# A change to a kernel

A Trainium2 kernel in raw Bass. Each change is traced through the code before it is run; then its result is given, and at the end why.

## The inputs

From the reference program:

~~~python
kernel_name = 'mk_conv_seq_d1_conv_nchw512_7d1596'
_drawn_inputs = setup_inputs
def setup_inputs(seed: int = 0):
    np.random.seed(seed)
    _w = jnp.asarray
    def _rec_inputs():
        import jax
        import jax.numpy as jnp
        _gk = jax.random.key(seed)
        x = 7.22e-05 + 1 * jax.random.normal(jax.random.fold_in(_gk, 1), (16, 512, 32, 32), jnp.float32)
        return x
    x = _rec_inputs()
    def _L0_conv_setup():
        import jax, jax.numpy as jnp
        import numpy as np
        B, C, H, W = (16, 512, 32, 32)
        GROUPS = 32
        EPS = 1e-05
        def _group_norm(x, w, b):
            Bs, Cs, Hs, Ws = x.shape
            xg = x.reshape(Bs, GROUPS, Cs // GROUPS, Hs, Ws)
            mean = xg.mean(axis=(2, 3, 4), keepdims=True)
            var = xg.var(axis=(2, 3, 4), keepdims=True)
            xn = (xg - mean) * jax.lax.rsqrt(var + EPS)
            xn = xn.reshape(Bs, Cs, Hs, Ws)
            return xn * w[None, :, None, None] + b[None, :, None, None]
        key = jax.random.key(seed)
        ks = jax.random.split(key, 7)
        s = 1.0 / np.sqrt(C)
        return {'x': jax.random.normal(ks[0], (B, C, H, W), dtype=jnp.float32), 'gn_w': jnp.ones((C,), dtype=jnp.float32), 'gn_b': jnp.zeros((C,), dtype=jnp.float32), 'qkv_w': jax.random.normal(ks[1], (3 * C, C), dtype=jnp.float32) * s, 'qkv_b': jnp.zeros((3 * C,), dtype=jnp.float32), 'proj_w': jax.random.normal(ks[2], (C, C), dtype=jnp.float32) * s, 'proj_b': jnp.zeros((C,), dtype=jnp.float32)}
    _L0_conv_all = _L0_conv_setup()
    _L0_conv_in = {k: v for k, v in _L0_conv_all.items() if k in ('gn_w', 'gn_b', 'qkv_w', 'qkv_b', 'proj_w', 'proj_b', )}
    del _L0_conv_all
    return {
        "x": x,
        "L0_conv_gn_w": _L0_conv_in["gn_w"],
        "L0_conv_gn_b": _L0_conv_in["gn_b"],
        "L0_conv_qkv_w": _L0_conv_in["qkv_w"],
        "L0_conv_qkv_b": _L0_conv_in["qkv_b"],
        "L0_conv_proj_w": _L0_conv_in["proj_w"],
        "L0_conv_proj_b": _L0_conv_in["proj_b"],
    }
def setup_inputs(seed=0):
    import zlib
    import numpy as np
    out = dict(_drawn_inputs(seed))
    spreads = {'L0_conv_gn_w': (1.0, 0.6),
     'L0_conv_gn_b': (0.0, 0.1),
     'L0_conv_qkv_b': (0.0, 0.1),
     'L0_conv_proj_b': (0.0, 0.1)}
    factors = {}
    for name, (base, spread) in spreads.items():
        noise = np.random.default_rng([zlib.crc32(name.encode()), seed]).standard_normal(out[name].shape)
        drawn = base * np.exp(spread * noise) if base else spread * noise
        out[name] = jnp.asarray(drawn.astype(out[name].dtype))
    for name, factor in factors.items():
        out[name] = (out[name] * factor).astype(out[name].dtype)
    return out
~~~

## The kernel

This version passes the check below. Parts that the changes do not touch are left out, as marked.

~~~python
from contextlib import ExitStack
import concourse.bass as bass
from concourse import mybir
P = 128
GROUPS = 32
EPS = 1e-5
ALU = mybir.AluOpType
ACT = mybir.ActivationFunctionType
F32 = mybir.dt.float32
F32R = mybir.dt.float32r
I32 = mybir.dt.int32
AX_X = mybir.AxisListType.X
RMAX = bass.bass_isa.ReduceOp.max
RADD = bass.bass_isa.ReduceOp.add
P1, P2, P3, P4, P5, P6, P7 = range(7)
def at(b, per_batch, k):
    return b * per_batch + k
def wait(eng, sem, value):
    if isinstance(value, int) and value <= 0:
        return
    eng.wait_ge(sem, value)
def group_norm_attention(nc, x, gn_w, gn_b, qkv_w, qkv_b, projT, proj_b, out):
    B, C, H, W = x.shape
    N = H * W
    CT = C // P
    NT = N // P
    CH = 512
    HC = C // 2
    GS = C // GROUPS
    SCALE = float(C) ** -0.5
    BANKS = 8
# ... lines 32 to 40 left out
    GH_ORDER = [(0, P1), (0, P7), (0, P6), (0, P2), (0, P4), (1, P1), (0, P3), (1, P7),
                (1, P2), (0, P5), (1, P6), (1, P4), (1, P3), (1, P5)]
    GH_AT = {sp: i + 1 for i, sp in enumerate(GH_ORDER)}
    GSUM_ORDER = [(0, P6), (0, P4), (0, P5), (1, P6), (1, P4), (1, P5)]
    GSUM_AT = {sp: i + 1 for i, sp in enumerate(GSUM_ORDER)}
    S_ORDER = [(0, P1), (0, P7), (0, P2), (1, P1), (0, P6), (1, P2), (1, P7), (1, P6), (0, P5), (1, P5),
# ... lines 47 to 55 stand in the diff
               (0, P4), (1, P4), (0, P3), (1, P3)]
    VN = 2 * len(V_ORDER)
    V_MM = {(r, *ip): r * len(V_ORDER) + k + 1 for r in range(2) for k, ip in enumerate(V_ORDER)}
    V_PARTS = [("c11", 0), ("c11", 1), ("c12", 0), ("c12", 1), ("low", 0), ("low", 1),
               ("c11", 2), ("c11", 3), ("c12", 2), ("c12", 3), ("low", 2), ("low", 3)]
# ... lines 61 to 63 left out
    V_AT = {p: i + 1 for i, p in enumerate(V_LOWER)}
    Q = NT // 2
    STATS = 2 * CT + 14
    SQ = 32
# ... lines 68 to 73 stand in the diff
        def sem(name):
            return ctx.enter_context(nc.semaphore(name))
        ps = ctx.enter_context(nc.psum_tensor("ps", [P, BANKS, CH], F32))
        with ExitStack() as early:
            wm_hi = early.enter_context(nc.sbuf_tensor("wm_hi", [P, 7, 2, HC], F32R))
            wm_lo = early.enter_context(nc.sbuf_tensor("wm_lo", [P, 7, 2, HC], F32R))
# ... lines 80 to 94 left out
        xs_a = sb("xs_a", [P, 2, N])
        with ExitStack() as early:
            st = early.enter_context(nc.sbuf_tensor("st", [P, NT, 2, CH], F32))
        pt_lo = sb("pt_lo", [P, NT, 2, CH], F32R)
        xs_b = sb("xs_b", [P, 2, N])
# ... lines 100 to 112 stand in the diff
        bn4 = bn[:, :, :, :].rearrange("p j a (s v) -> p j (a s) v", v=3)
        dmean, dsq, dvar = (sb(n, [P, CT, SUBS]) for n in ("dmean", "dsq", "dvar"))
        rstd, newt, c15 = (sb(n, [P, CT]) for n in ("rstd", "newt", "c15"))
        ha, hm, hb = (sb(n, [P, CT]) for n in ("ha", "hm", "hb"))
        few = sb("few", [P, 2, CH // P])
# ... lines 118 to 120 left out
        x0a_in, x0b_in, small_in = sem("x0a_in"), sem("x0b_in"), sem("small_in")
        xa_in, xa_copy_in, xb_in = sem("xa_in"), sem("xa_copy_in"), sem("xb_in")
        w_in = [[sem(f"w_in{k}{t}") for t in range(CT)] for k in range(4)]
        consts, changed = sem("consts"), sem("changed")
        ws_hid, ws_lod, ws_lod_pool = sem("ws_hid"), sem("ws_lod"), sem("ws_lod_pool")
        wp_mm = sem("wp_mm")
# ... lines 127 to 135 stand in the diff
        g_hid, g_lod = sem("g_hid"), sem("g_lod")
        s_mm, s_seed, s_ev, s_add = sem("s_mm"), sem("s_seed"), sem("s_ev"), sem("s_add")
        s_out7 = sem("s_out7")
        maxed, max_all, shifted, exped = sem("maxed"), sem("max_all"), sem("shifted"), sem("exped")
        p_hid, p_lod, summed, sum_all, inverse = (sem(n) for n in ("p_hid", "p_lod", "summed", "sum_all", "inverse"))
        spread, few_inv, few_out = sem("spread"), sem("few_inv"), sem("few_out")
        v_mm, v_hid, v_lod = sem("v_mm"), sem("v_hid"), sem("v_lod")
        pv_kept_hi = sem("pv_kept_hi")
        v_seed, v_out7, v_add = sem("v_seed"), sem("v_out7"), sem("v_add")
        o_mm, o_ev = sem("o_mm"), sem("o_ev")
        res0_in, res1_in, fin = sem("res0_in"), sem("res1_in"), sem("fin")
        scaled, done = sem("scaled"), sem("done")
        stored = [sem(f"stored{k}") for k in range(2)]
        last_in = sem("last_in")
        pool_at = sem("pool_at")
# ... lines 151 to 186 left out
        def channel_stats(dve, b, part):
            j, half = divmod(part, 2)
            first = isinstance(b, int) and b == 0
# ... lines 190 to 197 left out
            src = xs_tile(j)[:, half * CH:(half + 1) * CH] if first or j >= 2 else ob[:, part, :]
            nc.vector.bn_stats(bn[:, j, half, :], src).then_inc(stat, 1)
        def over_groups(dve, b, k, out, scale, offset):
# ... lines 201 to 205 left out
            nc.vector.tensor_scalar(group_t[:, :].rearrange("p (g s) -> p g s", s=GS),
                                    gsum[:, :].unsqueeze(2).broadcast_to([P, SQ // GS, GS]),
                                    scale, offset, ALU.mult, ALU.add).then_inc(stat, 1)
            dve.wait_ge(stat, at(b, STATS, k + 3))
            nc.vector.transpose(out[:, :], group_t[:, :]).then_inc(stat, 1)
        def group_means(dve, b):
            k = 2 * CT
            if isinstance(b, int) and b == 0:
                dve.wait_ge(consts, 2)
            dve.wait_ge(stat, at(b, STATS, k))
            nc.vector.reduce_sum(chan[:, 0:CT], bn4[:, :, :, 1], AX_X).then_inc(stat, 1)
            over_groups(dve, b, k + 1, group, 1.0 / (GS * SUBS), 0.0)
            k += 5
            dve.wait_ge(stat, at(b, STATS, k))
            nc.vector.tensor_tensor(dmean[:, :, :], bn4[:, :, :, 1],
                                    gmean.unsqueeze(2).broadcast_to([P, CT, SUBS]),
                                    ALU.subtract).then_inc(stat, 1)
            dve.wait_ge(stat, at(b, STATS, k + 1))
            nc.vector.tensor_tensor(dsq[:, :, :], dmean[:, :, :], dmean[:, :, :], ALU.mult).then_inc(stat, 1)
            dve.wait_ge(stat, at(b, STATS, k + 2))
            nc.vector.scalar_tensor_tensor(out=dvar[:, :, :], in0=bn4[:, :, :, 2], scalar=SUBS / N,
                                           in1=dsq[:, :, :], op0=ALU.mult, op1=ALU.add).then_inc(stat, 1)
            dve.wait_ge(stat, at(b, STATS, k + 3))
            nc.vector.reduce_sum(chan[:, 0:CT], dvar[:, :, :], AX_X).then_inc(stat, 1)
        def group_variances(dve, b):
            over_groups(dve, b, STATS - 5, group_v, 0.5 / (GS * SUBS), 0.5 * EPS)
# ... lines 232 to 240 stand in the diff
                nc.gpsimd.tensor_tensor(newt[:, :], newt[:, :], vhalf, ALU.mult).then_inc(coef, 1)
                pool.wait_ge(coef, at(b, COEFS, k + 2))
                nc.gpsimd.tensor_tensor(newt[:, :], c15[:, :], newt[:, :], ALU.subtract).then_inc(coef, 1)
                pool.wait_ge(coef, at(b, COEFS, k + 3))
                nc.gpsimd.tensor_tensor(rstd[:, :], rstd[:, :], newt[:, :], ALU.mult).then_inc(coef, 1)
                pool.wait_ge(coef, at(b, COEFS, k + 4))
                k += 4
            nc.gpsimd.tensor_tensor(ha[:, :], rstd[:, :], gnw[:, :], ALU.mult).then_inc(coef, 1)
            pool.wait_ge(coef, at(b, COEFS, k + 1))
            nc.gpsimd.tensor_tensor(hm[:, :], gmean, ha[:, :], ALU.mult).then_inc(coef, 1)
            pool.wait_ge(coef, at(b, COEFS, k + 2))
# ... lines 252 to 294 stand in the diff
            h_lo_half(dve, b, P2)
            h_lo_half(dve, b, P6)
            h_lo_half(dve, b, P4)
            h_s4(dve, b)
            h_lo_half(dve, b, P7)
            h_lo_half(dve, b, P3)
        def product(bank, lhs, rhs, first, last, seeded=False, cs=slice(0, CH)):
            (lh, ll), (rh, rl) = lhs, rhs
            nc.tensor.matmul(ps[:, bank, cs], lh, rh, start=first, stop=False, skip_group_check=seeded)
            nc.tensor.matmul(ps[:, bank, cs], lh, rl, start=False, stop=False, skip_group_check=seeded)
            return nc.tensor.matmul(ps[:, bank, cs], ll, rh, start=False, stop=last, skip_group_check=seeded)
        WQ, WK, WV, WPT = range(4)
# ... lines 307 to 313 stand in the diff
        pk_raw = [res[:, 2:4, :], ob[:, 2:4, :]]
        PB11, PB12 = pk_raw[0][:, :, 0:HC], pk_raw[0][:, :, HC:C]
        PB21, PB22 = pk_raw[1][:, :, 0:HC], pk_raw[1][:, :, HC:C]
        pk_lo = {P1: PB11, P2: PB21, P3: PB22, P6: PB12, P5: quarter(xs_b[:, 1, 0:CH]),
                 P7: quarter(xs_b[:, 1, CH:N]), P4: quarter(tot[:, 1, :])}
        pk_hi = {P1: ob[:, 0:2, 0:HC], P6: ob[:, 0:2, HC:C], P2: res[:, 0:2, 0:HC], P3: res[:, 0:2, HC:C],
                 P5: quarter(xs_b[:, 0, 0:CH]), P7: quarter(xs_b[:, 0, CH:N]), P4: quarter(tot[:, 0, :])}
        PV_KEPT = len(PV_ORDER) * 16
        PV_FROM = [ps[:, 4:6, :], ps[:, 6:8, :]]
        wsum = [ob[:, k, :].rearrange("p (t c) -> p t c", t=2) for k in range(CT)]
        W11, W12 = ps[:, 0:2, 0:HC], ps[:, 0:2, HC:C]
# ... lines 325 to 367 stand in the diff
                nc.scalar.activation(WS_HI[pair][:, i, t, :], RAW[pair][:, i, t, :], ACT.Copy).then_inc(ws_hid, 1)
        def weight_lo(eng, lod, pair, t):
            for i in range(2):
# ... lines 371 to 442 stand in the diff
            for part in range(2 * CT):
# ... lines 444 to 479 stand in the diff
                    pe.wait_ge(pv_raw, 2)
                if p == P5 and not first:
                    pe.wait_ge(o_ev, at(b, 2 * CT, O_EV[4 * s + 2] - 2 * CT))
                if p in (P6, P2):
# ... lines 484 to 489 left out
                js = slice(s * P, (s + 1) * P)
                for t in range(2):
                    mm = product(g_bank(s, what), (wm_hi[:, p, t, js], wm_lo[:, p, t, js]),
                                 (h_hi[:, p, t, :], h_lo[:, p, t, :]), p in (P1, P5) and t == 0,
                                 t == 1, seeded=True)
                mm.then_inc(g_mm, 1)
            def s_product(r, i, p):
# ... lines 497 to 518 left out
                for t in range(2):
                    mm = product(s_bank(i, what), (h_hi[:, p, t, ms], h_lo[:, p, t, ms]),
# ... lines 521 to 523 left out
            def v_product(r, i, p):
# ... lines 525 to 545 left out
                for t in range(2):
                    mm = product(s_bank(i, what), (h_hi[:, p, t, ms], h_lo[:, p, t, ms]),
# ... lines 548 to 560 left out
            def outputs(ch):
                for m in range(NT):
# ... lines 563 to 565 left out
                    for j in (0, 3, 2, 1):
                        js = slice(j * P, (j + 1) * P)
                        if m == 0:
                            bank_left(ch, j)
                        mm = product(4 * ch + j, (v_hi[:, m, js], v_lo[:, m, js]),
                                     (pt_hi[:, m, :], pt_lo[:, m, ch, :]), m == 0, m == NT - 1)
                    mm.then_inc(o_mm, 1)
            def outputs_by_tile():
                for half in range(2):
                    for j in range(CT):
                        js = slice(j * P, (j + 1) * P)
                        if half == 0:
                            bank_left(1, j)
                        for m in range(half * NT // 2, (half + 1) * NT // 2):
                            if j == 0:
                                pe.wait_ge(p_lod, at(b, 2 * Q, Q + m // 2 + 1))
                            mm = product(4 + j, (v_hi[:, m, js], v_lo[:, m, js]),
                                         (pt_hi[:, m, :], pt_lo[:, m, 1, :]), m == 0, m == NT - 1)
                        if half == 1:
                            mm.then_inc(o_mm, NT // CT)
# ... lines 586 to 593 stand in the diff
            for r in range(2):
                for i, p in V_ORDER:
                    v_product(r, i, p)
            outputs(0)
            if nxt is not None:
# ... lines 599 to 601 left out
        def act_batch(act, b, nxt, before):
            def pv_hi_half(p):
                nc.scalar.activation(pk_hi[p].bitcast(F32R), pk_lo[p], ACT.Copy).then_inc(pv_hid, 1)
            def g_seed_u(s):
                act.wait_ge(g_mm, at(b, GN, G_AT[s, P1]))
                if before is not None:
                    act.wait_ge(o_ev, at(b, 2 * CT, O_EV[4 * s + 1] - 2 * CT))
                nc.scalar.activation(ps[:, g_bank(s, "u"), :], ps[:, g_bank(s, "a"), :],
                                     ACT.Copy).then_inc(g_seed, 1)
            def g_seed_y(s):
# ... lines 612 to 614 left out
                nc.scalar.activation(ps[:, g_bank(s, "y"), :], ps[:, g_bank(s, "u"), :],
                                     ACT.Copy).then_inc(g_seed, 1)
            def g_p5_out(s):
                act.wait_ge(g_mm, at(b, GN, G_AT[s, P5]))
                nc.scalar.activation(G_P5[s], ps[:, g_bank(s, "r"), :], ACT.Copy).then_inc(g_p5, 1)
# ... lines 620 to 622 left out
            def g_hi_half(s, p):
                if p in (P4, P5, P6):
                    act.wait_ge(g_sum, at(b, 6, GSUM_AT[s, p]))
                else:
                    act.wait_ge(g_mm, at(b, GN, G_AT[s, {P1: P2, P2: P3, P3: P7, P7: P4}[p]]))
                off = g_offset(s, p)
                if off is None:
                    nc.scalar.activation(g_hi[:, p, s, :], g_from(s, p), ACT.Copy).then_inc(g_hid, 1)
                else:
                    nc.scalar.activation(g_hi[:, p, s, :], g_from(s, p), ACT.Identity, bias=off).then_inc(g_hid, 1)
# ... lines 633 to 674 left out
            def v_p7(r, i):
                act.wait_ge(v_mm, at(b, VN, V_MM[r, i, P7]))
# ... lines 677 to 682 left out
                nc.scalar.activation(res[:, 2 * r + i, 0:HC], ps[:, s_bank(i, "e"), 0:HC],
                                     ACT.Copy).then_inc(v_out7, 1)
            def v_hi_half(part, s):
                if part == "low":
                    act.wait_ge(v_add, at(b, 8, 4 * (s // 2) + 2 + s % 2 + 1))
                else:
                    act.wait_ge(v_mm, at(b, VN, V_MM[s // 2, s % 2, P2 if part == "c11" else P3]))
                src, (m, cs) = v_part(part, s)
                nc.scalar.activation(v_hi[:, m, cs], src, ACT.Copy).then_inc(v_hid, 1)
            def exponentials(ch, q):
                act.wait_ge(shifted, at(b, 2 * Q, ch * Q + q + 1))
                ms = slice(2 * q, 2 * q + 2)
                nc.scalar.activation(st[:, ms, ch, :], st[:, ms, ch, :], ACT.Exp, scale=SCALE).then_inc(exped, 1)
            def p_hi_half(ch, q):
                act.wait_ge(exped, at(b, 2 * Q, ch * Q + q + 1))
                if ch == 1:
                    act.wait_ge(o_mm, at(b, 2 * NT, 2 * q + 2))
                ms = slice(2 * q, 2 * q + 2)
# ... lines 701 to 727 stand in the diff
            g_hi_half(0, P2)
            g_hi_half(0, P4)
            g_b11_out(1)
            g_hi_half(1, P1)
            g_hi_half(0, P3)
            g_hi_half(1, P7)
            g_hi_half(1, P2)
            g_hi_half(0, P5)
            g_hi_half(1, P6)
# ... lines 737 to 746 stand in the diff
            s_seed_y(0, 1)
            if before is None:
                act.wait_ge(pv_sum, 4)
                for p in PV_ORDER[3:]:
                    pv_hi_half(p)
# ... lines 752 to 798 left out
            if nxt is not None:
                for j in range(CT):
                    normalize(act, nxt, j)
            p_hi_half(1, 1)
            exponentials(1, 2)
            exponentials(1, 3)
# ... lines 805 to 814 stand in the diff
                dve.wait_ge(g_mm, at(b, GN, G_AT[s, P6]))
                dve.wait_ge(g_p5, at(b, 2, s + 1))
                nc.vector.tensor_tensor(ps[:, g_bank(s, "u"), :], ps[:, g_bank(s, "u"), :], G_P5[s],
                                        ALU.add).then_inc(g_u4, 1)
            def g_t2(s):
                dve.wait_ge(g_mm, at(b, GN, G_AT[s, P4]))
                dve.wait_ge(g_b11, at(b, 2, s + 1))
                nc.vector.tensor_tensor(G_SUMS[s, P6], ps[:, g_bank(s, "r"), :], G_B11[s],
                                        ALU.add).then_inc(g_sum, 1)
            def g_t4(s):
                dve.wait_ge(g_mm, at(b, GN, G_AT[s, P3]))
                dve.wait_ge(g_sum, at(b, 6, GSUM_AT[s, P6]))
                nc.vector.tensor_tensor(G_SUMS[s, P4], ps[:, g_bank(s, "u"), :], G_SUMS[s, P6],
                                        ALU.subtract).then_inc(g_sum, 1)
            def g_t1(s):
                dve.wait_ge(g_mm, at(b, GN, G_AT[s, P7]))
                dve.wait_ge(g_sum, at(b, 6, GSUM_AT[s, P6]))
                nc.vector.tensor_tensor(G_SUMS[s, P5], ps[:, g_bank(s, "y"), :], G_SUMS[s, P6],
                                        ALU.subtract).then_inc(g_sum, 1)
            def g_lo_half(s, p):
                dve.wait_ge(g_hid, at(b, 14, GH_AT[s, p]))
                off = g_offset(s, p)
                if off is None:
                    nc.vector.tensor_tensor(g_lo[:, p, s, :], g_from(s, p), g_hi[:, p, s, :].bitcast(F32),
                                            ALU.subtract).then_inc(g_lod, 1)
# ... lines 840 to 928 left out
            def v_c21(r, i):
                dve.wait_ge(v_mm, at(b, VN, V_MM[r, i, P4]))
                low = res[:, 2 * r + i, :]
                nc.vector.tensor_tensor(low[:, 0:HC], ps[:, s_bank(i, "y"), 0:HC], low[:, 0:HC],
                                        ALU.add).then_inc(v_add, 1)
            def v_lo_half(part, s):
                dve.wait_ge(v_hid, at(b, VPN, V_HI_AT[part, s]))
                src, (m, cs) = v_part(part, s)
                nc.vector.tensor_tensor(v_lo[:, m, cs], src, v_hi[:, m, cs].bitcast(F32),
                                        ALU.subtract).then_inc(v_lod, 1)
            def last_tile(ch, j, k):
                nc.vector.tensor_tensor(ps[:, 4 * ch + j, :], ps[:, 4 * ch + j, :], tot[:, ch, :],
                                        ALU.mult).then_inc(scaled, 1)
                dve.wait_ge(scaled, k + 1)
                to = res[:, j, :] if ch == 0 else ob_tile(1, j)
                nc.vector.scalar_tensor_tensor(out=to, in0=ps[:, 4 * ch + j, :], scalar=obias[:, j:j + 1],
                                               in1=to, op0=ALU.add, op1=ALU.add).then_inc(done, 1)
# ... lines 946 to 951 left out
            if before is not None:
                for j in O_ORDER:
                    divided(1, j)
            g_u4_sum(0)
# ... lines 956 to 963 stand in the diff
            g_u4_sum(1)
            g_lo_half(0, P6)
            g_lo_half(0, P2)
            g_t4(0)
            g_lo_half(0, P4)
# ... lines 969 to 976 stand in the diff
            g_lo_half(0, P5)
            g_lo_half(1, P6)
            g_t4(1)
            g_lo_half(1, P4)
            g_lo_half(1, P3)
            g_t1(1)
            g_lo_half(1, P5)
            if before is not None:
# ... lines 985 to 990 stand in the diff
                running_max(0, 0, 1)
            s_c22(0, 0)
            s_c22(0, 1)
            if before is None:
# ... lines 995 to 1071 left out
            running_sum(1, 1)
            p_lo_half(1, 1)
            running_sum(1, 2)
            running_sum(1, 3)
# ... lines 1076 to 1082 stand in the diff
                for j in range(CT):
                    divided(0, j)
            inverted(1)
            if nxt is not None:
# ... lines 1087 to 1090 left out
        def pool_batch(pool, b, nxt, before):
            def max_over_partitions(ch):
                if before is None and ch == 0:
                    pool.wait_ge(changed, 1)
# ... lines 1095 to 1098 left out
                nc.gpsimd.partition_all_reduce(tot[:, ch, :], acc[:, ch, :], P, RMAX).then_inc(max_all, 1)
            def sum_over_partitions(ch):
                pool.wait_ge(summed, at(b, 2 * (NT - 1), (ch + 1) * (NT - 1)))
                pool.sem_inc(pool_at, 1)
                nc.gpsimd.partition_all_reduce(tot[:, ch, :], acc[:, ch, :], P, RADD).then_inc(sum_all, 1)
# ... lines 1104 to 1120 left out
        def sp_batch(sp, b, nxt, before):
            lo, hi = slice(0, CH), slice(CH, N)
# ... lines 1123 to 1179 left out
        def _(sp):
# ... lines 1181 to 1185 left out
        def _(pool):
# ... lines 1187 to 1189 left out
        def _(pe):
# ... lines 1191 to 1193 left out
        def _(act):
# ... lines 1195 to 1197 left out
        def _(dve):
# ... lines 1199 to 1218 left out
~~~

## The check

Each version is built for the chip and then run in the instruction-level simulator with its race detector on. The run must end, and the outputs must be finite and agree with the reference within bounds. A version can fail by a data race, a semaphore race, a deadlock, NaN or inf, wrong values, a read of memory that it has not written, or a refusal by the build. The simulator fills memory that was never written with NaN and refuses most reads of bytes that still belong to an earlier tile.

## Change 1, to the kernel above

~~~diff
--- before.py
+++ after.py
@@ -47,9 +47,13 @@
                (0, P4), (1, P4), (0, P3), (1, P3)]
     SN = 2 * len(S_ORDER)
     S_AT = {(r, *ip): r * len(S_ORDER) + k + 1 for r in range(2) for k, ip in enumerate(S_ORDER)}
-    H_ORDER = [P1, P5, P2, P6, P4, P7, P3]
-    H_AT = {p: i + 1 for i, p in enumerate(H_ORDER)}
-    HN = len(H_ORDER)
+    H_ORDERS = [P1, P5, P6, P2, P4, P3, P7], [P1, P5, P2, P6, P4, P7, P3]
+    HSUM_ORDERS = [P5, P6, P3, P7], [P5, P7, P6, P3]
+    HN = len(H_ORDERS[0])
+    def h_at(b, p):
+        return at(b, HN, H_ORDERS[not (isinstance(b, int) and b == 0)].index(p) + 1)
+    def hsum_at(b, p):
+        return at(b, 4, HSUM_ORDERS[not (isinstance(b, int) and b == 0)].index(p) + 1)
     O_ORDER = [0, 2, 1, 3]
     O_EV = {**{j: j + 1 for j in range(CT)}, **{CT + j: CT + k + 1 for k, j in enumerate(O_ORDER)}}
     V_ORDER = [(0, P1), (1, P1), (0, P7), (0, P6), (1, P7), (1, P6), (0, P2), (1, P2), (0, P5), (1, P5),
@@ -68,6 +72,7 @@
     SUBS = 4
     NEWTON = 3
     COEFS = 4 * NEWTON + 3
+    FIRST_COEFS = 3 * NEWTON + 3
     with ExitStack() as ctx:
         def sb(name, shape, dt=F32):
             return ctx.enter_context(nc.sbuf_tensor(name, shape, dt))
@@ -100,13 +105,13 @@
         ob = sb("ob", [P, CT, CH])
         res = sb("res", [P, CT, CH])
         acc, tot = sb("acc", [P, 2, CH]), sb("tot", [P, 2, CH])
-        ident = sb("ident", [P, P])
+        ones = sb("ones", [P, P])
         chan, chan_t, group_t, group = (sb(n, [P, SQ]) for n in ("chan", "chan_t", "group_t", "group"))
         group_v, gsum = sb("group_v", [P, SQ]), sb("gsum", [P, SQ // GS])
         gmean, vhalf = group[:, 0:CT], group_v[:, 0:CT]
         gnw, gnb = sb("gnw", [P, CT]), sb("gnb", [P, CT])
         bqkv = sb("bqkv", [P, 3 * CT])
-        bqkv_hi, bqkv_lo = sb("bqkv_hi", [P, 3 * CT], F32R), sb("bqkv_lo", [P, 3 * CT], F32R)
+        parts, cols = sb("parts", [P, 3 * CT, 2], F32R), sb("cols", [P, 2, 2, CT])
         bp = sb("bp", [P, CT])
         gbias, tbias, obias = sb("gbias", [P, CT]), sb("tbias", [P, 2]), sb("obias", [P, CT])
         bn = sb("bn", [P, CT, 2, 6])
@@ -127,9 +132,9 @@
         wm_out, wm_sum, wm_hid, wm_lod = sem("wm_out"), sem("wm_sum"), sem("wm_hid"), sem("wm_lod")
         pv_raw, pv_sum, pv_hid, pv_lod = sem("pv_raw"), sem("pv_sum"), sem("pv_hid"), sem("pv_lod")
         wm_kept, pv_kept, wm_in, pv_in = sem("wm_kept"), sem("pv_kept"), sem("wm_in"), sem("pv_in")
-        vec_mm, vec_ev, vec_out = sem("vec_mm"), sem("vec_ev"), sem("vec_out")
+        vec_mm, vec_ev, vec_in, vec_out = sem("vec_mm"), sem("vec_ev"), sem("vec_in"), sem("vec_out")
         bqkv_hid, bqkv_lod = sem("bqkv_hid"), sem("bqkv_lod")
-        stat, coef = sem("stat"), sem("coef")
+        stat, first_coef, coef = sem("stat"), sem("first_coef"), sem("coef")
         h_full, h_sum, h_hid, h_lod = sem("h_full"), sem("h_sum"), sem("h_hid"), sem("h_lod")
         g_mm, g_seed, g_u4, g_sum = sem("g_mm"), sem("g_seed"), sem("g_u4"), sem("g_sum")
         g_p5, g_b11 = sem("g_p5"), sem("g_b11")
@@ -232,9 +237,29 @@
             dve.wait_ge(stat, at(b, STATS, STATS - 1))
             nc.vector.tensor_scalar(rstd[:, :].bitcast(I32), vhalf.bitcast(I32), -0.5,
                                     float(0x5F3759DF - 0x400000), ALU.mult, ALU.add).then_inc(stat, 1)
+        def first_coefs(dve):
+            dve.wait_ge(stat, STATS)
+            dve.wait_ge(small_in, 4 * 16)
+            k = 0
+            for _ in range(NEWTON):
+                wait(dve, first_coef, k)
+                nc.vector.tensor_tensor(newt[:, :], rstd[:, :], vhalf, ALU.mult).then_inc(first_coef, 1)
+                dve.wait_ge(first_coef, k + 1)
+                nc.vector.tensor_tensor(newt[:, :], newt[:, :], rstd[:, :], ALU.mult).then_inc(first_coef, 1)
+                dve.wait_ge(first_coef, k + 2)
+                nc.vector.scalar_tensor_tensor(out=rstd[:, :], in0=newt[:, :], scalar=1.5, in1=rstd[:, :],
+                                               op0=ALU.subtract, op1=ALU.mult).then_inc(first_coef, 1)
+                k += 3
+            dve.wait_ge(first_coef, k)
+            nc.vector.scalar_tensor_tensor(out=ha[:, :], in0=rstd[:, :], scalar=(-1.0) ** NEWTON, in1=gnw[:, :],
+                                           op0=ALU.mult, op1=ALU.mult).then_inc(first_coef, 1)
+            dve.wait_ge(first_coef, k + 1)
+            nc.vector.tensor_tensor(hm[:, :], gmean, ha[:, :], ALU.mult).then_inc(first_coef, 1)
+            dve.wait_ge(first_coef, k + 2)
+            nc.vector.tensor_tensor(hb[:, :], gnb[:, :], hm[:, :], ALU.subtract).then_inc(first_coef, 1)
         def norm_coefs(pool, b):
             pool.wait_ge(stat, at(b, STATS, STATS))
-            k = 0
+            k = -COEFS
             for _ in range(NEWTON):
                 nc.gpsimd.tensor_tensor(newt[:, :], rstd[:, :], rstd[:, :], ALU.mult).then_inc(coef, 1)
                 pool.wait_ge(coef, at(b, COEFS, k + 1))
@@ -252,43 +277,50 @@
             nc.gpsimd.tensor_tensor(hb[:, :], gnb[:, :], hm[:, :], ALU.subtract).then_inc(coef, 1)
         def normalize(act, b, j):
             if j == 0:
-                act.wait_ge(coef, at(b, COEFS, COEFS))
-                if not (isinstance(b, int) and b == 0):
+                if isinstance(b, int) and b == 0:
+                    act.wait_ge(first_coef, FIRST_COEFS)
+                else:
+                    act.wait_ge(coef, at(b, COEFS, 0))
                     act.wait_ge(xa_in, at(b, 16, 0))
             nc.scalar.activation(xs_tile(j), xs_tile(j), ACT.Identity, bias=hb[:, j:j + 1],
                                  scale=ha[:, j:j + 1]).then_inc(h_full, 1)
         def h_hi_half(act, b, p):
             act.wait_ge(h_full, at(b, CT, 2 if p == P1 else CT))
             if p in (P5, P7, P6, P3):
-                act.wait_ge(h_sum, at(b, 4, [P5, P7, P6, P3].index(p) + 1))
+                act.wait_ge(h_sum, hsum_at(b, p))
             nc.scalar.activation(h_hi[:, p, :, :], H_FROM[p], ACT.Copy).then_inc(h_hid, 1)
         def h_lo_half(dve, b, p):
-            dve.wait_ge(h_hid, at(b, HN, H_AT[p]))
+            dve.wait_ge(h_hid, h_at(b, p))
             nc.vector.tensor_tensor(h_lo[:, p, :, :], H_FROM[p], h_hi[:, p, :, :].bitcast(F32),
                                     ALU.subtract).then_inc(h_lod, 1)
-        def h_sums(dve, b):
+        def h_s1(dve, b):
             dve.wait_ge(h_full, at(b, CT, CT))
             if not (isinstance(b, int) and b == 0):
                 dve.wait_ge(v_lod, at(b, VPN, 0))
             nc.vector.tensor_tensor(hsum, A21, A22, ALU.add).then_inc(h_sum, 1)
-            dve.wait_ge(h_sum, at(b, 4, 1))
+        def h_s3(dve, b):
+            dve.wait_ge(h_sum, hsum_at(b, P5))
             nc.vector.tensor_tensor(A21, A11, A21, ALU.subtract).then_inc(h_sum, 1)
         def h_s2(dve, b):
-            dve.wait_ge(h_lod, at(b, HN, H_AT[P5]))
+            dve.wait_ge(h_lod, h_at(b, P5))
             nc.vector.tensor_tensor(hsum, hsum, A11, ALU.subtract).then_inc(h_sum, 1)
         def h_s4(dve, b):
-            dve.wait_ge(h_sum, at(b, 4, 3))
-            dve.wait_ge(h_lod, at(b, HN, H_AT[P4]))
+            dve.wait_ge(h_sum, hsum_at(b, P6))
+            dve.wait_ge(h_lod, h_at(b, P4))
             nc.vector.tensor_tensor(A22, A12, hsum, ALU.subtract).then_inc(h_sum, 1)
+        def scores_offset(dve):
+            dve.wait_ge(vec_in, 2 * 16)
+            nc.vector.tensor_tensor(gbias[:, :], cols[:, 0, 0, :], cols[:, 0, 1, :], ALU.add).then_inc(vec_out, 1)
+            dve.wait_ge(vec_out, 1)
+            nc.vector.tensor_tensor(tbias[:, :], gbias[:, 2:4], gbias[:, 0:2], ALU.subtract).then_inc(vec_out, 1)
+            dve.wait_ge(vec_out, 2)
         def output_offset(dve):
-            row_to_columns(dve, 1, obias)
+            dve.wait_ge(vec_in, 4 * 16)
             dve.wait_ge(small_in, 4 * 16)
+            nc.vector.tensor_tensor(obias[:, :], cols[:, 1, 0, :], cols[:, 1, 1, :], ALU.add).then_inc(vec_out, 1)
+            dve.wait_ge(vec_out, 3)
             nc.vector.tensor_tensor(obias[:, :], obias[:, :], bp[:, :], ALU.add).then_inc(vec_out, 1)
-            dve.wait_ge(vec_out, 6)
-        def scores_offset(dve):
-            row_to_columns(dve, 0, gbias)
-            nc.vector.tensor_tensor(tbias[:, :], gbias[:, 2:4], gbias[:, 0:2], ALU.subtract).then_inc(vec_out, 1)
-        H_LATE = H_ORDER[-2:]
+            dve.wait_ge(vec_out, 4)
         def h_rest(dve, b):
             h_lo_half(dve, b, P5)
             h_s2(dve, b)
@@ -307,7 +339,7 @@
         PAIRS = ((WQ, WK), (WV, WPT))
         RAW, WS_HI, WS_LO = (raw0, raw1), (ws0_hi, ws1_hi), (ws0_lo, ws1_lo)
         U_BANK, O_BANK = 7, 4
-        POOL_TILES = 2
+        POOL_TILES = 3
         def quarter(row):
             return row.rearrange("p (t c) -> p t c", t=2)
         PV_ORDER = [P1, P2, P3, P5, P7, P6, P4]
@@ -325,43 +357,50 @@
         W21, W22 = ps[:, 2:4, 0:HC], ps[:, 2:4, HC:C]
         WT1, WT3, WT2, WT4 = wsum
         W12_OUT = WT4
-        WM_FROM = [(P1, W11), (P2, W21), (P3, W22), (P5, WT1), (P7, WT3), (P6, WT2), (P4, WT4)]
+        WM_FROM = [(P1, W11), (P2, W21), (P3, W22), (P5, WT1), (P6, WT2), (P7, WT3), (P4, WT4)]
+        WM_AT = {p: k + 1 for k, (p, src) in enumerate(WM_FROM)}
         def load_weights(sp, pair):
             for t in range(CT):
                 for i, k in enumerate(PAIRS[pair]):
                     src = wpv[:, t, :] if k == WPT else wv[k, :, t, :]
                     sp.dma_start(RAW[pair][:, i, t, :], src).then_inc(w_in[k][t], 16)
-        def weight_product(pe, pair):
-            hi, lo = WS_HI[pair], WS_LO[pair]
+        def weight_product(pe):
+            hi, lo = WS_HI[0], WS_LO[0]
             for t in range(CT):
-                if pair == 0:
-                    pe.wait_ge(ws_lod, 2 * t + 2)
-                elif t < POOL_TILES:
-                    pe.wait_ge(ws_lod_pool, 2 * t + 2)
-                else:
-                    pe.wait_ge(ws_lod, 2 * (CT - POOL_TILES + t) + 2)
+                pe.wait_ge(ws_lod, 2 * t + 2)
                 for j in range(CT):
-                    if pair == 1 and t == 0 and j == U_BANK - CT:
-                        pe.wait_ge(vec_ev, 1)
                     js = slice(j * P, (j + 1) * P)
-                    mm = product(pair * CT + j, (hi[:, 0, t, js], lo[:, 0, t, js]),
-                                 (hi[:, 1, t, :], lo[:, 1, t, :]), t == 0, t == CT - 1)
+                    mm = product(j, (hi[:, 0, t, js], lo[:, 0, t, js]), (hi[:, 1, t, :], lo[:, 1, t, :]),
+                                 t == 0, t == CT - 1)
                     if t == CT - 1:
                         mm.then_inc(wp_mm, 1)
-        def offset_product(pe, pair, first, bank):
+        def values_product(pe, t, lower):
+            hi, lo = WS_HI[1], WS_LO[1]
+            if not lower:
+                pe.wait_ge(ws_hid, 2 * (CT + t) + 2)
+            elif t < POOL_TILES:
+                pe.wait_ge(ws_lod_pool, 2 * t + 2)
+            else:
+                pe.wait_ge(ws_lod, 2 * (CT - POOL_TILES + t) + 2)
+            for j in range(CT):
+                js = slice(j * P, (j + 1) * P)
+                bank = ps[:, CT + j, :]
+                if lower:
+                    nc.tensor.matmul(bank, hi[:, 0, t, js], lo[:, 1, t, :], start=False, stop=False)
+                    mm = nc.tensor.matmul(bank, lo[:, 0, t, js], hi[:, 1, t, :], start=False, stop=t == CT - 1)
+                    if t == CT - 1:
+                        mm.then_inc(wp_mm, 1)
+                else:
+                    if t == 0 and CT + j == U_BANK:
+                        pe.wait_ge(vec_ev, 1)
+                    nc.tensor.matmul(bank, hi[:, 0, t, js], hi[:, 1, t, :], start=t == 0, stop=False)
+        def offset_rows(pe, pair, first, bank):
             for t in range(CT):
-                left = [v[:, first + t:first + t + 1].broadcast_to([P, P]) for v in (bqkv_hi, bqkv_lo)]
-                mm = product(bank, left, (WS_HI[pair][:, 1, t, :], WS_LO[pair][:, 1, t, :]), t == 0, t == CT - 1)
+                nc.tensor.matmul(ps[0:2, bank, :], parts[:, first + t, :], WS_HI[pair][:, 1, t, :],
+                                 start=t == 0, stop=False)
+                mm = nc.tensor.matmul(ps[0:2, bank, :], parts[:, first + t, :], WS_LO[pair][:, 1, t, :],
+                                      start=False, stop=t == CT - 1)
             mm.then_inc(vec_mm, 1)
-        def row_to_columns(dve, k, out):
-            dve.wait_ge(vec_ev, k + 1)
-            dve.wait_ge(consts, 5)
-            row, diag = (st[:, k, i, :].rearrange("p (j c) -> p j c", c=P) for i in range(2))
-            nc.vector.tensor_tensor(diag, row, ident[:, :].unsqueeze(1).broadcast_to([P, CT, P]),
-                                    ALU.mult).then_inc(vec_out, 1)
-            dve.wait_ge(vec_out, 3 * k + 1)
-            nc.vector.reduce_sum(out[:, :], diag, AX_X).then_inc(vec_out, 1)
-            dve.wait_ge(vec_out, 3 * k + 2)
         def weight_hi(act, pair, t):
             for i, k in enumerate(PAIRS[pair]):
                 act.wait_ge(w_in[k][t], 16)
@@ -371,72 +410,78 @@
                 eng.wait_ge(ws_hid, (pair * CT + t) * 2 + i + 1)
                 eng.tensor_tensor(WS_LO[pair][:, i, t, :], RAW[pair][:, i, t, :],
                                   WS_HI[pair][:, i, t, :].bitcast(F32), ALU.subtract).then_inc(lod, 1)
+        def offset_columns(sp, k):
+            sp.wait_ge(vec_ev, k + 1)
+            for r in range(2):
+                sp.dma_start(cols[:, k, r, :], st[r:r + 1, k, 0, :].rearrange("o (p j) -> o p j", p=P)).then_inc(vec_in, 16)
         def sp_setup(sp):
             load_weights(sp, 0)
             sp.dma_start(xs_a[:, :, :], xv[0, :, 0:2, :]).then_inc(x0a_in, 16)
             sp.dma_start(xs_b[:, :, :], xv[0, :, 2:4, :]).then_inc(x0b_in, 16)
             load_weights(sp, 1)
+            offset_columns(sp, 0)
             sp.wait_ge(wm_lod, 7)
             for k, w in enumerate((wm_hi, wm_lo)):
                 sp.dma_start(wm_keep[k], w[:, :, :, :].rearrange("p k t c -> p (k t c)").bitcast(F32)).then_inc(wm_kept, 16)
+            offset_columns(sp, 1)
             sp.wait_ge(wm_kept, 32)
         def pool_setup(pool):
             for vec, src in ((gnw, gn_w), (gnb, gn_b), (bqkv, qkv_b), (bp, proj_b)):
                 pool.dma_start(vec[:, :], src).then_inc(small_in, 16)
             nc.gpsimd.memset(c15[:, :], 1.5).then_inc(consts, 1)
             nc.gpsimd.memset(chan[:, :], 0.0).then_inc(consts, 1)
-            nc.gpsimd.memset(ident[:, :], 1.0).then_inc(consts, 1)
-            pool.wait_ge(consts, 3)
-            nc.gpsimd.affine_select(out=ident[:, :], in_=ident[:, :], compare_op=ALU.is_ge, fill=0.0, base=0,
-                                    pattern=[[-1, P]], channel_multiplier=1).then_inc(consts, 1)
-            pool.wait_ge(consts, 4)
-            nc.gpsimd.affine_select(out=ident[:, :], in_=ident[:, :], compare_op=ALU.is_ge, fill=0.0, base=0,
-                                    pattern=[[1, P]], channel_multiplier=-1).then_inc(consts, 1)
+            nc.gpsimd.memset(ones[:, :], 1.0).then_inc(consts, 1)
             pool.wait_ge(small_in, 4 * 16)
             pool.wait_ge(bqkv_hid, 1)
-            nc.gpsimd.tensor_tensor(bqkv_lo[:, :], bqkv[:, :], bqkv_hi[:, :].bitcast(F32),
+            nc.gpsimd.tensor_tensor(parts[:, :, 1], bqkv[:, :], parts[:, :, 0].bitcast(F32),
                                     ALU.subtract).then_inc(bqkv_lod, 1)
             for t in range(POOL_TILES):
+                if t == 1:
+                    pool.wait_ge(first_coef, FIRST_COEFS)
                 weight_lo(pool, ws_lod_pool, 1, t)
-            norm_coefs(pool, 0)
-            pool.wait_ge(consts, 5)
-            nc.gpsimd.partition_all_reduce(tot[:, 0, 0:P], ident[:, :], P, RMAX).then_inc(changed, 1)
+            pool.wait_ge(consts, 3)
+            pool.wait_ge(h_lod, HN)
+            nc.gpsimd.partition_all_reduce(tot[:, 0, 0:P], ones[:, :], P, RMAX).then_inc(changed, 1)
         def pe_setup(pe):
-            weight_product(pe, 0)
+            weight_product(pe)
             pe.wait_ge(bqkv_lod, 1)
-            offset_product(pe, 0, 0, U_BANK)
-            weight_product(pe, 1)
-            pe.wait_ge(wm_lod, 7)
-        def offset_row(act, k, bank):
+            offset_rows(pe, 0, 0, U_BANK)
+            for t, lower in ((0, False), (1, False), (0, True), (2, False), (3, False), (1, True)):
+                values_product(pe, t, lower)
+        def offset_rows_out(act, k, bank):
             act.wait_ge(vec_mm, k + 1)
-            nc.scalar.activation(st[:, k, 0, :], ps[:, bank, :], ACT.Copy).then_inc(vec_ev, 1)
+            nc.scalar.activation(st[0:2, k, 0, :].rearrange("r (p j) -> r j p", p=P),
+                                 ps[0:2, bank, :].rearrange("r (j p) -> r j p", p=P), ACT.Copy).then_inc(vec_ev, 1)
+        def wm_upper(act, ks):
+            for k in ks:
+                p, src = WM_FROM[k]
+                wait(act, wm_sum, k - 2)
+                nc.scalar.activation(wm_hi[:, p, :, :], src, ACT.Copy).then_inc(wm_hid, 1)
+        def wm_lower(dve, ks):
+            for k in ks:
+                p, src = WM_FROM[k]
+                dve.wait_ge(wm_hid, k + 1)
+                nc.vector.tensor_tensor(wm_lo[:, p, :, :], src, wm_hi[:, p, :, :].bitcast(F32),
+                                        ALU.subtract).then_inc(wm_lod, 1)
         def act_setup(act):
             for t in range(CT):
                 weight_hi(act, 0, t)
             act.wait_ge(small_in, 4 * 16)
-            nc.scalar.activation(bqkv_hi[:, :], bqkv[:, :], ACT.Copy).then_inc(bqkv_hid, 1)
+            nc.scalar.activation(parts[:, :, 0], bqkv[:, :], ACT.Copy).then_inc(bqkv_hid, 1)
             weight_hi(act, 1, 0)
             weight_hi(act, 1, 1)
             act.wait_ge(wp_mm, CT)
             nc.scalar.activation(W12_OUT, W12, ACT.Copy).then_inc(wm_out, 1)
-            for k, (p, src) in enumerate(WM_FROM):
-                if k == 3:
-                    weight_hi(act, 1, 2)
-                    weight_hi(act, 1, 3)
-                    offset_row(act, 0, U_BANK)
-                wait(act, wm_sum, k - 2)
-                nc.scalar.activation(wm_hi[:, p, :, :], src, ACT.Copy).then_inc(wm_hid, 1)
+            wm_upper(act, range(0, 3))
+            offset_rows_out(act, 0, U_BANK)
+            weight_hi(act, 1, 2)
+            weight_hi(act, 1, 3)
             normalize(act, 0, 0)
             normalize(act, 0, 1)
-            act.wait_ge(wp_mm, CT)
             h_hi_half(act, 0, P1)
             normalize(act, 0, 2)
             normalize(act, 0, 3)
-            act.wait_ge(wp_mm, 2 * CT)
-            act.wait_ge(wm_lod, 7)
-            nc.scalar.activation(pk_raw[0], PV_FROM[0], ACT.Copy).then_inc(pv_raw, 1)
-            h_hi_half(act, 0, P5)
-            nc.scalar.activation(pk_raw[1], PV_FROM[1], ACT.Copy).then_inc(pv_raw, 1)
+            wm_upper(act, range(3, 5))
         def dve_setup(dve):
             for t in range(CT):
                 weight_lo(dve, ws_lod, 0, t)
@@ -444,36 +489,40 @@
                 channel_stats(dve, 0, part)
             group_means(dve, 0)
             group_variances(dve, 0)
+            first_coefs(dve)
             dve.wait_ge(wm_hid, 3)
             nc.vector.tensor_tensor(WT1, W12_OUT, W11, ALU.subtract).then_inc(wm_sum, 1)
-            nc.vector.tensor_tensor(WT3, W22, W12_OUT, ALU.subtract).then_inc(wm_sum, 1)
             dve.wait_ge(wm_sum, 1)
             nc.vector.tensor_tensor(WT2, W22, WT1, ALU.subtract).then_inc(wm_sum, 1)
+            nc.vector.tensor_tensor(WT3, W22, W12_OUT, ALU.subtract).then_inc(wm_sum, 1)
             dve.wait_ge(wm_sum, 3)
             nc.vector.tensor_tensor(WT4, WT2, W21, ALU.subtract).then_inc(wm_sum, 1)
+            wm_lower(dve, range(0, 2))
+            h_lo_half(dve, 0, P1)
+            wm_lower(dve, range(2, 3))
             for t in range(POOL_TILES, CT):
                 weight_lo(dve, ws_lod, 1, t)
-            for k, (p, src) in enumerate(WM_FROM):
-                dve.wait_ge(wm_hid, k + 1)
-                nc.vector.tensor_tensor(wm_lo[:, p, :, :], src, wm_hi[:, p, :, :].bitcast(F32),
-                                        ALU.subtract).then_inc(wm_lod, 1)
-            h_lo_half(dve, 0, P1)
-            h_sums(dve, 0)
+            h_s1(dve, 0)
+            wm_lower(dve, range(3, 4))
             h_lo_half(dve, 0, P5)
             h_s2(dve, 0)
+            wm_lower(dve, range(4, 5))
+            h_lo_half(dve, 0, P6)
             h_lo_half(dve, 0, P2)
-            h_lo_half(dve, 0, P6)
+            wm_lower(dve, range(5, 7))
             scores_offset(dve)
         def pe_batch(pe, b, nxt):
             first = isinstance(b, int) and b == 0
             def g_product(s, p):
                 if s == 0:
-                    pe.wait_ge(h_lod, at(b, HN, H_AT[p]))
+                    pe.wait_ge(h_lod, h_at(b, p))
                 if (s, p) == G_ORDER[0]:
                     if not first:
                         pe.wait_ge(wm_in, at(b, 32, 0))
                 if p == P1 and not first:
                     pe.wait_ge(o_ev, at(b, 2 * CT, O_EV[4 * s] - 2 * CT))
+                if s == 0 and first:
+                    pe.wait_ge(wm_lod, WM_AT[p])
                 if (s, p) == (1, P1) and first:
                     pe.wait_ge(vec_ev, 2)
                 if (s, p) == (1, P5) and first:
@@ -586,8 +635,11 @@
             for s, p in G_ORDER:
                 g_product(s, p)
                 if first and (s, p) == (0, P1):
+                    values_product(pe, 2, True)
+                    values_product(pe, 3, True)
+                if first and (s, p) == (0, P5):
                     pe.wait_ge(pv_raw, 1)
-                    offset_product(pe, 1, 2 * CT, O_BANK)
+                    offset_rows(pe, 1, 2 * CT, O_BANK)
             for r in range(2):
                 for i, p in S_ORDER:
                     s_product(r, i, p)
@@ -701,27 +753,32 @@
                 nc.scalar.activation(pt_hi[:, ms, :], st[:, ms, ch, :], ACT.Copy).then_inc(p_hid, 1)
             g_seed_u(0)
             if before is None:
+                h_hi_half(act, b, P5)
+                wm_upper(act, range(5, 7))
+                act.wait_ge(wp_mm, 2 * CT)
+                nc.scalar.activation(pk_raw[0], PV_FROM[0], ACT.Copy).then_inc(pv_raw, 1)
+                h_hi_half(act, b, P6)
                 h_hi_half(act, b, P2)
-                h_hi_half(act, b, P6)
             g_p5_out(0)
             if before is None:
-                offset_row(act, 1, O_BANK)
+                offset_rows_out(act, 1, O_BANK)
                 h_hi_half(act, b, P4)
-                for p in H_LATE:
-                    h_hi_half(act, b, p)
-                act.wait_ge(pv_raw, 2)
-                pv_hi_half(P1)
-                act.wait_ge(h_sum, 4)
-                act.wait_ge(h_lod, H_AT[P6])
-                pv_hi_half(P2)
-                pv_hi_half(P3)
+                act.wait_ge(wm_lod, 7)
+                nc.scalar.activation(pk_raw[1], PV_FROM[1], ACT.Copy).then_inc(pv_raw, 1)
             g_seed_y(0)
             g_b11_out(0)
             if before is None:
-                act.wait_ge(vec_out, 3)
-            g_hi_half(0, P1)
-            g_seed_u(1)
-            g_p5_out(1)
+                act.wait_ge(pv_raw, 1)
+                g_seed_u(1)
+                h_hi_half(act, b, P3)
+                g_p5_out(1)
+                act.wait_ge(vec_out, 2)
+                g_hi_half(0, P1)
+                h_hi_half(act, b, P7)
+            else:
+                g_hi_half(0, P1)
+                g_seed_u(1)
+                g_p5_out(1)
             g_hi_half(0, P7)
             g_hi_half(0, P6)
             g_seed_y(1)
@@ -737,10 +794,20 @@
             s_seed_u(0, 0)
             g_hi_half(1, P4)
             g_hi_half(1, P3)
+            if before is None:
+                act.wait_ge(pv_raw, 2)
+                pv_hi_half(P1)
             s_p7(0, 0)
+            if before is None:
+                act.wait_ge(vec_in, 4 * 16)
             s_c11(0, 0)
             s_seed_u(0, 1)
+            if before is None:
+                act.wait_ge(h_sum, 4)
+                pv_hi_half(P2)
             g_hi_half(1, P5)
+            if before is None:
+                pv_hi_half(P3)
             s_seed_y(0, 0)
             s_c11(0, 1)
             s_p7(0, 1)
@@ -805,10 +872,10 @@
             p_hi_half(1, 2)
             if nxt is not None:
                 act.wait_ge(v_mm, at(b, VN, VN))
-                h_hi_half(act, nxt, H_ORDER[0])
+                h_hi_half(act, nxt, P1)
             p_hi_half(1, 3)
             if nxt is not None:
-                for p in H_ORDER[1:]:
+                for p in H_ORDERS[1][1:]:
                     h_hi_half(act, nxt, p)
         def dve_batch(dve, b, nxt, before):
             def g_u4_sum(s):
@@ -956,8 +1023,9 @@
             if before is None:
                 h_lo_half(dve, b, P4)
                 h_s4(dve, b)
+                h_lo_half(dve, b, P3)
+                h_s3(dve, b)
                 h_lo_half(dve, b, P7)
-                h_lo_half(dve, b, P3)
             g_lo_half(0, P1)
             g_lo_half(0, P7)
             g_t2(0)
@@ -969,8 +1037,6 @@
             g_lo_half(1, P1)
             g_lo_half(0, P3)
             g_lo_half(1, P7)
-            if before is None:
-                output_offset(dve)
             g_t1(0)
             g_t2(1)
             g_lo_half(1, P2)
@@ -985,6 +1051,7 @@
                 for j in range(CT):
                     finish(0, j)
             else:
+                output_offset(dve)
                 values_operands(dve)
                 values_lower(dve, range(0, 3))
             if before is not None:
@@ -1076,7 +1143,8 @@
             inverted(0)
             p_lo_half(1, 2)
             if nxt is not None:
-                h_sums(dve, nxt)
+                h_s1(dve, nxt)
+                h_s3(dve, nxt)
                 h_lo_half(dve, nxt, P1)
             p_lo_half(1, 3)
             if nxt is not None:
~~~

### Trace

1. The hunks, in order.
- `H_ORDERS`, `HSUM_ORDERS`, `h_at`, `hsum_at`: separate orders for batch 0.
- `FIRST_COEFS`; `ident` becomes `ones`; `bqkv_hi/lo` become `parts` and `cols`; new semaphores `vec_in`, `first_coef`.
- `first_coefs` on DVE; `norm_coefs` counts from `-COEFS`; `h_sums` is split.
- `scores_offset` and `output_offset` read `cols`.
- `POOL_TILES` 3; `WM_FROM` reordered; `values_product`, `offset_rows`, `offset_columns` added.
- Setup bodies of sp, pool, pe, act and dve are rearranged.
- `g_product` waits per part on `wm_lod`; batch 0 order on act and dve changes.

2. Coefficients. Does the sign come out? Each trip forms `newt = y*vhalf`, then `newt*y`, then `(newt - 1.5)*y`, which is minus the Newton step. The square ignores sign. Three trips give minus, and `scalar=(-1.0) ** NEWTON` restores it. Counts: trips end at 3, 6, 9; `ha` 10, `hm` 11, `hb` 12 = `FIRST_COEFS`. Each read waits on its producer. For batch 1 the pool waits run from `15 - 15 + 1` = 1 and end at 15, and `at(2, 15, 0)` = 30 is what a third batch expects. `newt` passes from DVE to Pool: pool has waited `first_coef` 12 in setup. Closed.

3. h orders. Batch 0 sums on dve: `h_s1`, `h_s2`, `h_s4`, `h_s3`, matching [P5, P6, P3, P7]. Act halves: P1, P5, P6, P2, P4, P3, P7, matching `H_ORDERS[0]`; dve low halves follow that same order. Later batches: `h_s1`, `h_s3`, then `h_rest` with P5, `h_s2`, `h_s4`, matching [P5, P7, P6, P3]. Is the dropped act wait `h_lod` for P6 needed before `pv_hi_half(P2)`? `h_s4` waits `h_lod` 5, which includes P6 at 3, and act still waits `h_sum` 4. Closed by `act.wait_ge(h_sum, 4)`.

4. W sums. `wm_sum` is 1 for WT1, 2 for WT2, 3 for WT3, 4 for WT4. `WM_FROM` has P5, P6, P7, P4 at k = 3..6, waiting 1..4. WT4 overwrites `W12_OUT`, last read by WT3, after `dve.wait_ge(wm_sum, 3)`. Closed.

5. PE no longer waits `wm_lod` 7 before G. The lines with `g_bank` are left out; the waits `O_EV[4 * s]`, `+1`, `+2` suggest a, u, r at 4s, 4s+1, 4s+2. Then (0,P1) writes bank 0, last read as W11 by `wm_lower` k=0, and `WM_AT[P1]` is 1. (0,P5) writes bank 2 and waits `wm_lod` 4, past the W21 and W22 reads. No fault visible.

6. Values product. Banks 4 to 7 start at t=0 of the upper part and stop at t=3 of the lower part. t=2 lower waits `ws_lod_pool` 6, and Pool does three tiles. t=3 lower waits `ws_lod` 2*(4-3+3)+2 = 10, that is 8 from pair 0 plus 2 from dve. Bank 7 waits `vec_ev` 1, incremented by act before `weight_hi(1, 2)`. Bank 4 is restarted by the second `offset_rows` only after `pv_raw` 1. The start flag clears only that bank's bits, as the Trainium skill's PSUM page states. Closed.

7. Deadlock. Act runs seed_u(0), h_hi P5, then waits `wp_mm` 8. PE reaches that with no need of later act work: tile 3's low half comes from dve before `h_s1`. The vec chain is `vec_ev` 1, sp's column DMAs, dve `scores_offset`, act's `vec_out` 2; nothing in it waits back on act past `g_p5_out(1)`. `g_seed_u(1)` now stands before h_hi P3, so (1,P1) must come before (0,P3) and (0,P7) on PE. `G_ORDER` is left out, so this is not decided here.

8. Layout of `cols`. Act writes `st[r, 4p + j]` from `ps[r, 128j + p]`; the DMA takes four consecutive words per destination partition, so `cols[p, k, r, j]` is offset 128j + p. The SBUF source steps within one partition, which is legal. Source shape [1,128,4] against destination [128,4] has equal element counts; whether the builder objects is not shown. `parts` gives two stationary columns, high and low, so rows 0 and 1 sum to the full product.

9. Who fills `vec_in`? `offset_columns(sp, 0)` issues two DMAs of +16 after `vec_ev` 1. `offset_columns(sp, 1)` issues two more of +16 on the same semaphore after `vec_ev` 2. DVE's first reader waits `dve.wait_ge(vec_in, 2 * 16)`. Can the second pair contribute to that 32? Between the pairs sp waits only `wm_lod` 7 and `vec_ev` 2; it never waits `vec_in`. `wm_lod` 7 comes from `wm_lower(dve, range(5, 7))`, before `scores_offset`. `vec_ev` 2 comes from act after `vec_mm` 2 and `g_p5_out(0)`, neither depending on `vec_out` or `vec_in`; act's `vec_out` 2 wait comes later. So nothing orders the second pair's issue after the first pair's completion.

10. Does the queue save it? The Trainium skill's page on DMA says completion is not FIFO per issuing engine, and warns that two DMAs in flight on one semaphore let a wait pass before the earlier one has fully landed. Here increments of four DMAs, 64 in total, can meet a wait for 32. `cols[:, 0, ...]` could then be read before it is written. Elsewhere in its setup the kernel gives loads their own semaphores (`w_in` per tile, `x0a_in` against `x0b_in`) or waits for the whole count, as with `small_in` 64 and `wm_kept` 32. The waits for `4 * 16` in `output_offset` and on act are full counts and sound.

11. Remaining places. `tot[:, 0, 0:P]` is now written by Pool after `h_lod` 7. Act also writes `tot[:, 0, :]` as `pk_hi[P4]`; the printed lines held no order between them before either, and the lines that might wait `changed` are left out. `pk_raw[1]` overwrites WT2 and WT4 only after `act.wait_ge(wm_lod, 7)`. `ones` is read after `consts` 3.

12. Weighing. Arithmetic, counts and PSUM reuse close. The one fault shown by printed lines is the partial wait of 32 on `vec_in`, while a second, unordered pair of DMAs increments the same semaphore. Timing would usually give right values, since much work separates the pairs, but the check runs a detector for such waits. The forecast is a semaphore race at `scores_offset`, with some chance that the detector treats one queue's DMAs as ordered.

Verdict before the run: it fails with a semaphore race (chance of passing: 38 in 100).

### Result

The version failed with a semaphore race.

~~~text
SemaphoreRace: SP (I-77) increments semaphore 142:vec_in from 32 to 48 and is not ordered after DVE (I-3840)'s wait for it >= 32, which can be met by SP (I-71) (incremented it to 16), SP (I-72) (incremented it to 32) and also by SP (I-72) (incremented it to 32) and this update: on hardware the wait may pass after either.
~~~

## Trying a fix

Step 9 found this fault. SP's I-71 and I-72 are the first column pair, and I-77, which lifts vec_in from 32 to 48, belongs to the second. DVE's I-3840 waits for 32 in scores_offset. The second pair must be issued after the first pair's full count.

~~~diff
--- before.py
+++ after.py
@@ -412,4 +412,5 @@
                                   WS_HI[pair][:, i, t, :].bitcast(F32), ALU.subtract).then_inc(lod, 1)
         def offset_columns(sp, k):
+            wait(sp, vec_in, 2 * 16 * k)
             sp.wait_ge(vec_ev, k + 1)
             for r in range(2):
~~~

For k = 0 the helper emits no wait; for k = 1 SP waits for 32, so the increments to 48 and 64 come after the two that DVE's wait counted. Those two depend on no later SP work, so the wait adds no cycle. The full counts of 64 stay right. The remaining risk is a fault that the race hid: a data race on reused storage, or the order in G_ORDER that step 7 left open. Chance of passing: 80 in 100.

The patched version passed the check.

The run confirms that the reported race is gone and that no other fault shows; the patched version was not run on a chip. The patch cures the fault and gives up only the overlap of the two column pairs. The cause's "must be issued after the first pair's full count" is too strong: issue after DVE's wait, or a semaphore for each pair, would also be safe. The printed lines show no further place to mend.

## Why change 1 failed

An increment that a wait did not count is safe when it is ordered after the wait, or after the increments that the wait counted; otherwise the wait can be met without one of the copies it stands for. The rule is the race detector's, and the Trainium skill's DMA page agrees with it. Before the change, `row_to_columns` brought the rows into columns on DVE, without a DMA and without `vec_in`.

A chip could be harmed: completion is not FIFO per issuing engine. Actual harm is not run, and the work between the pairs probably makes it rare.

The trace in hindsight. The forecast was right. Step 9 decided it, and step 10 added the completion rule. One remark is incomplete: step 11 says that the lines that might wait for `changed` are left out, but `pool.wait_ge(changed, 1)` is printed in `max_over_partitions`. That wait is on Pool, so it does not order Act's write of `tot`, and the forecast does not rest on it. Step 2 misplaces one number: in batch 1 the last Pool wait on `coef` printed in `norm_coefs` is for 14, and the count of `coef` ends at 15, for which Act waits in `normalize`. Its conclusion stands. The recounts hold: `FIRST_COEFS` 12, tile 3 waiting for `ws_lod` 10, tile 2 for `ws_lod_pool` 6, the full `vec_in` count 64.

Step 5 inferred the banks and step 7 left `G_ORDER` open, both on left-out lines. The patched version keeps those lines and passes, so in the simulator the order does not deadlock, and the builder accepts the reshaped copy doubted in step 8. Step 11's doubt about `tot` also stands unchanged there, without a report. Step 12's doubt about one queue's DMAs is settled for this case: the detector does not treat the two pairs' increments of `vec_in` as ordered.

To carry over. When a change makes two batches of DMAs increment one semaphore and a reader waits for the first batch's count alone, check that every increment of the second batch is ordered, directly or through other waits, after the reader's wait or after the first batch's full count. If it is neither, add such an order, let the reader wait for the total of both batches where that makes no deadlock, or give each batch its own semaphore.
